# A change to a kernel

A Trainium2 kernel in raw Bass. Each change is traced through the code before it is run; then its result is given, and at the end why.

## The inputs

The reference program's inputs, by name, type and shape:

~~~text
dense_ctx: float32 [512, 16]
ids: int32 [512, 32]
tbl_0: float32 [1000, 64]
tbl_1: float32 [1250, 64]
tbl_2: float32 [1250, 64]
tbl_3: float32 [1250, 64]
tbl_4: float32 [1000, 64]
tbl_5: float32 [1250, 64]
tbl_6: float32 [125000, 64]
tbl_7: float32 [12500, 64]
tbl_8: float32 [1250, 64]
tbl_9: float32 [1000, 64]
tbl_10: float32 [12500, 64]
tbl_11: float32 [1250, 64]
tbl_12: float32 [1000, 64]
tbl_13: float32 [1000, 64]
tbl_14: float32 [1250, 64]
tbl_15: float32 [1250, 64]
tbl_16: float32 [1000, 64]
tbl_17: float32 [1250, 64]
tbl_18: float32 [1250, 64]
tbl_19: float32 [1250, 64]
tbl_20: float32 [1250, 64]
tbl_21: float32 [1000, 64]
tbl_22: float32 [1250, 64]
tbl_23: float32 [125000, 64]
tbl_24: float32 [12500, 64]
tbl_25: float32 [125000, 64]
tbl_26: float32 [1250, 64]
tbl_27: float32 [1000, 64]
tbl_28: float32 [1250, 64]
tbl_29: float32 [1250, 64]
tbl_30: float32 [1250, 64]
tbl_31: float32 [1250, 64]
W_top1: float32 [512, 512]
b_top1: float32 [512]
W_top2: float32 [512, 256]
b_top2: float32 [256]
W_top3: float32 [256, 1]
L0_rec_kernel: float32 [64, 496, 64]
~~~

## The kernel

This version passes the check below.

~~~python
from contextlib import ExitStack
import numpy as np
import concourse.bass as bass
from concourse import mybir
ALU = mybir.AluOpType
ACT = mybir.ActivationFunctionType
F32 = mybir.dt.float32
F32R = mybir.dt.float32r
I32 = mybir.dt.int32
B, F, E = 512, 32, 64
D1, D2, DENSE = 512, 256, 16
P = 128
BT = B // P
NC = F // 2
NPAIR = F * (F - 1) // 2
ZT = (NPAIR + DENSE) // P
CHUNK_UNITS = 4
CHUNK_BLOCKS = 2 * CHUNK_UNITS
CHUNK = CHUNK_BLOCKS * P
K_SLOTS = 3
SLOTS = 3
PROD_SLOTS = 6
SPLIT_SLOTS = 2
X_SLOTS = 6
SEL_AT = 31
def pair_index(i, j):
    return i * (2 * F - i - 1) // 2 + j - i - 1
def make_blocks():
    blocks = []
    for j in range(2, F):
        blocks += [(a, j) for a in range(j // 2)]
        if j % 4 == 3:
            blocks += [(j // 2 - 1, j - 2), (j // 2, j)]
    return [block for n in range(0, len(blocks), 2) for block in sorted(blocks[n:n + 2])]
def block_pairs(a, j):
    return [(i, j) for i in (2 * a, 2 * a + 1) if i < j]
def place_rows(blocks):
    room = [[32] * 4 for _ in range(ZT)]
    room[ZT - 1][3] -= DENSE
    tile, odd, places, rows = 0, None, [], np.full(NPAIR + DENSE, -1, np.int64)
    for a, j in blocks:
        pairs = block_pairs(a, j)
        if not any(room[tile]):
            tile += 1
        quad = int(np.argmax(room[tile])) if len(pairs) == 2 or odd is None else odd
        if len(pairs) == 1:
            odd = quad if odd is None else None
        full = 32 - (DENSE if (tile, quad) == (ZT - 1, 3) else 0)
        at = full - room[tile][quad]
        room[tile][quad] -= len(pairs)
        assert room[tile][quad] >= 0
        for k, (i, j) in enumerate(pairs):
            rows[tile * P + 32 * quad + at + k] = pair_index(i, j)
        places.append((tile, quad, at, at == 0, room[tile][quad] == 0))
    rows[rows < 0] = NPAIR + np.arange(DENSE)
    return places, rows
BLOCKS = make_blocks()
PLACES, Z_ROWS = place_rows(BLOCKS)
NU = len(BLOCKS) // 2
N_CHUNKS = NU // CHUNK_UNITS
Z_CLOSES = [max(n for n, p in enumerate(PLACES) if p[0] == t) for t in range(ZT)]
Z_SIGNALS = sorted(set(Z_CLOSES) | set(range(3, 2 * NU, 4)))
Z_ROWS_LAST = P - DENSE
ALONE_UNTIL = 12
GROUPS = [(f,) for f in range(1, ALONE_UNTIL)] + [(f, f + 1) for f in range(ALONE_UNTIL, F, 2)]
def group_of(f):
    return next(g for g, fields in enumerate(GROUPS) if f in fields)
def z_signal(block):
    return 1 + sum(n < block for n in Z_SIGNALS)
def make_steps():
    lat, first, row = 0.2, 5.0, 1.06
    unit_t, sum_t, turn_t, mult_t, klo_t, khi_t, pool_t = 0.88, 1.0, 0.43, 1.2, 1.15, 1.05, 2.4
    arrive = [first + row * BT * (f + 1) for f in range(F)]
    pool_free = arrive[-1]
    pe = act = dve = pool = 0.0
    steps, on_pool = [], []
    split_end, hl_turned, hl_out, xt_out, klo_end = [], [], [], [], []
    unit_end, mult_end, sums_end, slot_free = [], [], [], []
    hl_of = {f: g for g, fields in enumerate(GROUPS) for f in fields}
    def split(g):
        nonlocal act, dve
        free = hl_turned[g - SPLIT_SLOTS] if g >= SPLIT_SLOTS else 0.0
        act = max(act, arrive[GROUPS[g][-1]], free + lat) + 0.2 + 0.21 * len(GROUPS[g])
        dve = max(dve, act + lat) + 0.1 + 0.27 * len(GROUPS[g])
        split_end.append(dve)
        steps.append(("split", g))
    def ksplit(m):
        nonlocal act, dve, pool
        free = unit_end[CHUNK_UNITS * (m - K_SLOTS + 1) - 1] if m >= K_SLOTS else 0.0
        act = max(act, free + lat, 6.0 + 3 * m) + khi_t
        if act > pool_free:
            pool = max(pool, act + lat) + pool_t
            klo_end.append(pool)
            on_pool.append(m)
        else:
            dve = max(dve, act + lat) + klo_t
            klo_end.append(dve)
        steps.append(("ksplit", m))
    def slot():
        return slot_free[-SLOTS] + lat if len(slot_free) >= SLOTS else 0.0
    for m in range(K_SLOTS):
        ksplit(m)
    while len(sums_end) < NU // 2 - 1:
        options = []
        g, c, u, v = len(hl_out), len(xt_out), len(unit_end), len(sums_end)
        if g < len(split_end):
            options.append((max(pe, split_end[g] + lat, slot()), 0, "hl"))
        if c < NC:
            at = max(arrive[2 * c + 1], xt_out[-1] + lat if c else 0.0)
            options.append((max(pe, at), 1, "xt"))
        if u < NU:
            pair = BLOCKS[2 * u:2 * u + 2]
            groups = [hl_of[j] for _, j in pair]
            enough = u < PROD_SLOTS or len(sums_end) > (u - PROD_SLOTS) // 2
            if max(groups) < g and max(a for a, _ in pair) < c and enough:
                at = max(hl_out[k] for k in groups) + lat
                options.append((max(pe, at, slot(), klo_end[u // CHUNK_UNITS] + lat), 2, "unit"))
        if 2 * v + 2 <= u and v < NU // 2 - 1:
            options.append((max(pe, mult_end[2 * v + 1] + lat), 3, "sum"))
        soon = min(options)[0] if options else 1e9
        if len(split_end) < len(GROUPS):
            g = len(split_end)
            if arrive[GROUPS[g][-1]] <= soon and (g < SPLIT_SLOTS or g - SPLIT_SLOTS < len(hl_turned)):
                split(g)
                continue
        at, _, what = min(options)
        if what == "hl":
            g = len(hl_out)
            pe = at + turn_t * len(GROUPS[g])
            hl_turned.append(pe)
            act = max(act, pe + lat) + 0.15 + 0.43 * len(GROUPS[g])
            hl_out.append(act)
            slot_free.append(act)
            steps.append(("hl", g))
        if what == "xt":
            pe = at + turn_t
            act = max(act, pe + lat) + 0.58
            xt_out.append(act)
            steps.append(("xt", len(xt_out) - 1))
        if what == "unit":
            pe = at + unit_t
            unit_end.append(pe)
            dve = max(dve, pe + lat, xt_out[max(a for a, _ in pair)] + lat) + mult_t
            mult_end.append(dve)
            slot_free.append(dve)
            steps.append(("unit", u))
            m = (u + 1) // CHUNK_UNITS + K_SLOTS - 1
            if (u + 1) % CHUNK_UNITS == 0 and m < N_CHUNKS:
                ksplit(m)
        if what == "sum":
            pe = at + sum_t
            sums_end.append(pe)
            steps.append(("sum", v))
            for t in range(ZT - 1):
                if 4 * v <= Z_CLOSES[t] < 4 * v + 4:
                    act = max(act, pe + lat) + 0.6
                    pe = max(pe, act + lat)
    return steps, on_pool[0]
STEPS, POOL_FIRST = make_steps()
SLOT_USERS = [step for step in STEPS if step[0] in ("hl", "unit")]
SLOT_OF = {step: n % SLOTS for n, step in enumerate(SLOT_USERS)}
LAST_SLOT = SLOT_OF["unit", NU - 1]
TOWER_SLOTS = [(LAST_SLOT + 1) % SLOTS, (LAST_SLOT + 2) % SLOTS]
def selectors():
    s = np.zeros((P, 2, 64), np.float32)
    s[:E, :, SEL_AT] = 1
    s[E:, 0, SEL_AT + 1] = 1
    return s
def build(nc, ids, tables, kblocks, dense_t, w1, b1, w2, b2, w3, ident, sel, y):
    with ExitStack() as ctx:
        def sb(name, shape, dt=F32):
            return ctx.enter_context(nc.sbuf_tensor(name, shape, dt))
        def sem(name):
            return ctx.enter_context(nc.semaphore(name))
        ids_sb = sb("ids_sb", [P, F, BT], I32)
        ident_sb = sb("ident_sb", [P, P])
        sel_sb = sb("sel_sb", [P, 2, 64])
        x_nat = sb("x_nat", [P, X_SLOTS, BT, 2, E])
        x_parts = sb("x_parts", [P, SPLIT_SLOTS, BT, 2, 2, E], F32R)
        x_t = sb("x_t", [P, NC, B])
        x_hl = sb("x_hl", [P, F, B], F32R)
        k_raw = sb("k_raw", [P, K_SLOTS, CHUNK])
        k_hi = sb("k_hi", [P, K_SLOTS, CHUNK], F32R)
        k_lo = sb("k_lo", [P, K_SLOTS, CHUNK], F32R)
        prod = sb("prod", [P, PROD_SLOTS, 2, B])
        z_t = sb("z_t", [P, ZT, B])
        w1_sb = sb("w1_sb", [P, ZT, D1])
        w2_sb = sb("w2_sb", [P, D1 // P, D2])
        w3_sb = sb("w3_sb", [P, D2 // P])
        b1_sb = sb("b1_sb", [P, D1 // P])
        b2_sb = sb("b2_sb", [P, D2 // P])
        h1_t = k_raw[:, 0:2, :].rearrange("p s (n b) -> p (s n) b", b=B)
        h2_t = k_raw[:, 2, :].rearrange("p (n b) -> p n b", b=B)
        y_sb = sb("y_sb", [1, B])
        t_ps = ctx.enter_context(nc.psum_tensor("t_ps", [P, 2 * SLOTS, B], F32))
        z_ps = ctx.enter_context(nc.psum_tensor("z_ps", [P, B], F32))
        turn_ps = ctx.enter_context(nc.psum_tensor("turn_ps", [P, BT, P], F32))
        def h1_ps(n):
            return t_ps[:, 2 * TOWER_SLOTS[n // 2] + n % 2, :]
        def h2_ps(n):
            return t_ps[:, 2 * LAST_SLOT + n, :]
        ids_in = sem("ids_in")
        consts_in = sem("consts_in")
        tower_in = sem("tower_in")
        dense_in = sem("dense_in")
        gathered = [sem(f"gathered{f}") for f in range(F)]
        k_in = [sem(f"k_in{s}") for s in range(K_SLOTS)]
        x_hi_done = sem("x_hi_done")
        x_lo_done = sem("x_lo_done")
        hl_turned = sem("hl_turned")
        hl_out = sem("hl_out")
        xt_turned = sem("xt_turned")
        xt_out = sem("xt_out")
        k_hi_done = sem("k_hi_done")
        k_lo_dve = sem("k_lo_dve")
        k_lo_pool = sem("k_lo_pool")
        units_done = sem("units_done")
        prod_done = sem("prod_done")
        z_summed = sem("z_summed")
        z_out = sem("z_out")
        h1_ps_done = sem("h1_ps_done")
        h1_act = sem("h1_act")
        h1_dve = sem("h1_dve")
        h2_ps_done = sem("h2_ps_done")
        h2_act = sem("h2_act")
        h2_dve = sem("h2_dve")
        y_ps_done = sem("y_ps_done")
        y_done = sem("y_done")
        y_stored = sem("y_stored")
        block = ctx.enter_context(nc.Block())
        def wait_k_lo(eng, m):
            if m < POOL_FIRST:
                eng.wait_ge(k_lo_dve, m + 1)
            else:
                eng.wait_ge(k_lo_pool, m - POOL_FIRST + 1)
        def parts_of(g):
            first, n = GROUPS[g][0], len(GROUPS[g])
            parts = x_parts[:, g % SPLIT_SLOTS, :, 0:n, :, :]
            rows = x_nat[:, (first // 2) % X_SLOTS, :, first % 2:first % 2 + n, :]
            return parts, rows
        @block.sync
        def _(sp):
            sp.dma_start(ids_sb[:, :, :], ids).then_inc(ids_in, 16)
            sp.dma_start(ident_sb[:, :], ident).then_inc(consts_in, 16)
            sp.dma_start(sel_sb[:, :, :], sel).then_inc(consts_in, 16)
            for m in range(N_CHUNKS):
                s = m % K_SLOTS
                if m >= K_SLOTS:
                    wait_k_lo(sp, m - K_SLOTS)
                for half in range(2):
                    sp.dma_start(k_raw[half * E:(half + 1) * E, s, :],
                                 kblocks[:, m * CHUNK:(m + 1) * CHUNK]).then_inc(k_in[s], 16)
                if m == 2 * K_SLOTS:
                    sp.dma_start(w1_sb[:, :, :], w1).then_inc(tower_in, 16)
                    sp.dma_start(w2_sb[:, :, :], w2).then_inc(tower_in, 16)
                    sp.dma_start(w3_sb[:, :], w3).then_inc(tower_in, 16)
                    sp.dma_start(b1_sb[:, :], b1).then_inc(tower_in, 16)
                    sp.dma_start(b2_sb[:, :], b2).then_inc(tower_in, 16)
                    sp.dma_start(z_t[P - DENSE:P, ZT - 1, :], dense_t).then_inc(dense_in, 16)
            sp.wait_ge(y_done, 1)
            sp.dma_start(y, y_sb[:, :]).then_inc(y_stored, 16)
            sp.wait_ge(y_stored, 16)
        @block.gpsimd
        def _(pool):
            pool.wait_ge(ids_in, 16)
            for f in range(F):
                c = f // 2
                if f % 2 == 0 and c >= X_SLOTS:
                    old = 2 * (c - X_SLOTS) + 1
                    pool.wait_ge(x_lo_done, 1 + group_of(old))
                    pool.wait_ge(xt_turned, c - X_SLOTS + 1)
                for bt in range(BT):
                    pool.indirect_dma_start(
                        x_nat[:, c % X_SLOTS, bt, f % 2, :], None, tables[f],
                        bass.IndirectOffsetOnAxis(ap=ids_sb[:, f, bt:bt + 1], axis=0),
                    ).then_inc(gathered[f], 16)
            for m in range(POOL_FIRST, N_CHUNKS):
                s = m % K_SLOTS
                pool.wait_ge(k_hi_done, m + 1)
                pool.wait_ge(units_done, CHUNK_UNITS * (m - K_SLOTS + 1))
                nc.gpsimd.tensor_tensor(k_lo[:, s, :], k_raw[:, s, :], k_hi[:, s, :].bitcast(F32),
                                        ALU.subtract).then_inc(k_lo_pool, 1)
        @block.scalar
        def _(act):
            for what, n in STEPS:
                if what == "ksplit":
                    s = n % K_SLOTS
                    act.wait_ge(k_in[s], 32 * (n // K_SLOTS + 1))
                    if n >= K_SLOTS:
                        act.wait_ge(units_done, CHUNK_UNITS * (n - K_SLOTS + 1))
                    nc.scalar.activation(k_hi[:, s, :], k_raw[:, s, :], ACT.Copy).then_inc(k_hi_done, 1)
                if what == "split":
                    for f in GROUPS[n]:
                        act.wait_ge(gathered[f], 16 * BT)
                    if n >= SPLIT_SLOTS:
                        act.wait_ge(hl_turned, n - SPLIT_SLOTS + 1)
                    parts, rows = parts_of(n)
                    nc.scalar.activation(parts[:, :, :, 0, :], rows, ACT.Copy).then_inc(x_hi_done, 1)
                if what == "hl":
                    first, size, s = GROUPS[n][0], len(GROUPS[n]), SLOT_OF[what, n]
                    act.wait_ge(hl_turned, n + 1)
                    nc.scalar.activation(x_hl[:, first:first + size, :], t_ps[:, 2 * s:2 * s + size, :],
                                         ACT.Copy).then_inc(hl_out, 1)
                if what == "xt":
                    act.wait_ge(xt_turned, n + 1)
                    nc.scalar.activation(x_t[:, n, :], turn_ps[:, :, :].rearrange("p t b -> p (t b)"),
                                         ACT.Copy).then_inc(xt_out, 1)
                if what == "sum":
                    for t in range(ZT - 1):
                        if 4 * n <= Z_CLOSES[t] < 4 * n + 4:
                            act.wait_ge(z_summed, z_signal(Z_CLOSES[t]))
                            nc.scalar.activation(z_t[:, t, :], z_ps[:, :], ACT.Copy).then_inc(z_out, 1)
            act.wait_ge(z_summed, z_signal(Z_CLOSES[ZT - 1]))
            nc.scalar.activation(z_t[0:Z_ROWS_LAST, ZT - 1, :], z_ps[0:Z_ROWS_LAST, :],
                                 ACT.Copy).then_inc(z_out, 1)
            for n in range(0, D1 // P, 2):
                act.wait_ge(h1_ps_done, n + 1)
                act.wait_ge(tower_in, 16 * 5)
                nc.scalar.activation(h1_t[:, n, :], h1_ps(n), ACT.Relu,
                                     bias=b1_sb[:, n:n + 1]).then_inc(h1_act, 1)
            act.wait_ge(h2_ps_done, 1)
            nc.scalar.activation(h2_t[:, 0, :], h2_ps(0), ACT.Relu,
                                 bias=b2_sb[:, 0:1]).then_inc(h2_act, 1)
        @block.vector
        def _(dve):
            for what, n in STEPS:
                if what == "split":
                    dve.wait_ge(x_hi_done, n + 1)
                    parts, rows = parts_of(n)
                    nc.vector.tensor_tensor(parts[:, :, :, 1, :], rows, parts[:, :, :, 0, :].bitcast(F32),
                                            ALU.subtract).then_inc(x_lo_done, 1)
                if what == "ksplit" and n < POOL_FIRST:
                    s = n % K_SLOTS
                    dve.wait_ge(k_hi_done, n + 1)
                    if n >= K_SLOTS:
                        dve.wait_ge(units_done, CHUNK_UNITS * (n - K_SLOTS + 1))
                    nc.vector.tensor_tensor(k_lo[:, s, :], k_raw[:, s, :], k_hi[:, s, :].bitcast(F32),
                                            ALU.subtract).then_inc(k_lo_dve, 1)
                if what == "unit":
                    s, a, a2 = SLOT_OF[what, n], BLOCKS[2 * n][0], BLOCKS[2 * n + 1][0]
                    if a == a2:
                        by = x_t[:, a:a + 1, :].to_broadcast([P, 2, B])
                    else:
                        by = x_t[:, a:a2 + 1:a2 - a, :]
                    dve.wait_ge(units_done, n + 1)
                    dve.wait_ge(xt_out, max(a, a2) + 1)
                    if n >= PROD_SLOTS:
                        dve.wait_ge(z_summed, z_signal(2 * (n - PROD_SLOTS) + 1))
                    nc.vector.tensor_tensor(prod[:, n % PROD_SLOTS, :, :], t_ps[:, 2 * s:2 * s + 2, :],
                                            by, ALU.mult).then_inc(prod_done, 1)
            for k, n in enumerate(range(1, D1 // P, 2)):
                dve.wait_ge(h1_ps_done, n + 1)
                dve.wait_ge(tower_in, 16 * 5)
                nc.vector.tensor_scalar(h1_t[:, n, :], h1_ps(n), b1_sb[:, n:n + 1], 0.0,
                                        ALU.add, ALU.max).then_inc(h1_dve, 1)
            dve.wait_ge(h2_ps_done, 2)
            nc.vector.tensor_scalar(h2_t[:, 1, :], h2_ps(1), b2_sb[:, 1:2], 0.0,
                                    ALU.add, ALU.max).then_inc(h2_dve, 1)
            dve.wait_ge(y_ps_done, 1)
            nc.vector.tensor_copy(y_sb[:, :], z_ps[0:1, :]).then_inc(y_done, 1)
        @block.tensor
        def _(pe):
            def wait_slot(step):
                use = SLOT_USERS.index(step)
                if use >= SLOTS:
                    what, n = SLOT_USERS[use - SLOTS]
                    if what == "hl":
                        pe.wait_ge(hl_out, n + 1)
                    else:
                        pe.wait_ge(prod_done, n + 1)
                return SLOT_OF[step]
            def turn_hl(g):
                s = wait_slot(("hl", g))
                pe.wait_ge(x_lo_done, g + 1)
                parts, _ = parts_of(g)
                for k in range(len(GROUPS[g])):
                    for bt in range(BT):
                        last = nc.tensor.transpose(
                            t_ps[:, 2 * s + k, bt * P:(bt + 1) * P],
                            parts[:, bt, k, :, :].bitcast(F32).rearrange("p h e -> p (h e)"), ident_sb[:, :])
                last.then_inc(hl_turned, 1)
            def turn_xt(c):
                for f in (2 * c, 2 * c + 1):
                    pe.wait_ge(gathered[f], 16 * BT)
                if c:
                    pe.wait_ge(xt_out, c)
                for bt in range(BT):
                    last = nc.tensor.transpose(turn_ps[:, bt, :],
                                               x_nat[:, c % X_SLOTS, bt, :, :].rearrange("p a e -> p (a e)"),
                                               ident_sb[:, :])
                last.then_inc(xt_turned, 1)
            def products(u):
                s = wait_slot(("unit", u))
                m = u // CHUNK_UNITS
                if u % CHUNK_UNITS == 0:
                    wait_k_lo(pe, m)
                for q in range(2):
                    at = ((2 * u + q) % CHUNK_BLOCKS) * P
                    j = BLOCKS[2 * u + q][1]
                    pe.wait_ge(hl_out, group_of(j) + 1)
                    for k, part in enumerate((k_hi, k_lo)):
                        last = nc.tensor.matmul(t_ps[:, 2 * s + q, :], part[:, m % K_SLOTS, at:at + P],
                                                x_hl[:, j, :], start=(k == 0), stop=(k == 1))
                last.then_inc(units_done, 1)
            def sums(v):
                pe.wait_ge(prod_done, 2 * v + 2)
                for n in range(4 * v, 4 * v + 4):
                    tile, quad, at, first, final = PLACES[n]
                    lone = int(len(block_pairs(*BLOCKS[n])) == 1)
                    if tile and n == Z_CLOSES[tile - 1] + 1:
                        pe.wait_ge(z_out, tile)
                    last = nc.tensor.matmul(z_ps[32 * quad:32 * quad + 32, :],
                                            sel_sb[:, lone, SEL_AT - at:SEL_AT - at + 32],
                                            prod[:, (n // 2) % PROD_SLOTS, n % 2, :],
                                            start=first, stop=final)
                    if n in Z_SIGNALS:
                        last.then_inc(z_summed, 1)
            def tower1(t):
                pe.wait_ge(z_out, t + 1)
                for n in range(D1 // P):
                    last = nc.tensor.matmul(h1_ps(n), w1_sb[:, t, n * P:(n + 1) * P], z_t[:, t, :],
                                            start=(t == 0), stop=(t == ZT - 1))
                    if t == ZT - 1:
                        last.then_inc(h1_ps_done, 1)
            pe.wait_ge(consts_in, 32)
            for what, n in STEPS:
                if what == "hl":
                    turn_hl(n)
                if what == "xt":
                    turn_xt(n)
                if what == "unit":
                    products(n)
                if what == "sum":
                    sums(n)
            pe.wait_ge(tower_in, 16 * 5)
            pe.wait_ge(dense_in, 16)
            pe.wait_ge(prod_done, NU - 1)
            for t in range(ZT - 1):
                tower1(t)
            sums(NU // 2 - 1)
            tower1(ZT - 1)
            for t in range(D1 // P):
                if t % 2 == 0:
                    pe.wait_ge(h1_act, t // 2 + 1)
                else:
                    pe.wait_ge(h1_dve, t // 2 + 1)
                for n in range(D2 // P):
                    last = nc.tensor.matmul(h2_ps(n), w2_sb[:, t, n * P:(n + 1) * P],
                                            h1_t[:, t, :], start=(t == 0), stop=(t == D1 // P - 1))
                    if t == D1 // P - 1:
                        last.then_inc(h2_ps_done, 1)
            pe.wait_ge(h2_act, 1)
            nc.tensor.matmul(z_ps[0:1, :], w3_sb[:, 0:1], h2_t[:, 0, :], start=True, stop=False)
            pe.wait_ge(h2_dve, 1)
            nc.tensor.matmul(z_ps[0:1, :], w3_sb[:, 1:2], h2_t[:, 1, :], start=False,
                             stop=True).then_inc(y_ps_done, 1)
def lay_out(inputs):
    f32 = np.float32
    k = np.asarray(inputs["L0_rec_kernel"])
    blocks = np.zeros((E, 2 * NU, 2, E), f32)
    for n in range(2 * NU):
        for h, (i, j) in enumerate(block_pairs(*BLOCKS[n])):
            blocks[:, n, h, :] = k[:, pair_index(i, j), :]
    rows = lambda w, t: np.ascontiguousarray(w.reshape(t, P, -1).transpose(1, 0, 2))
    out = {
        "ids": np.ascontiguousarray(np.asarray(inputs["ids"]).reshape(BT, P, F).transpose(1, 2, 0)),
        "kblocks": blocks.reshape(E, 2 * NU * P),
        "dense_t": np.ascontiguousarray(np.asarray(inputs["dense_ctx"]).T),
        "w1": rows(np.asarray(inputs["W_top1"])[Z_ROWS], ZT),
        "b1": np.ascontiguousarray(np.asarray(inputs["b_top1"]).reshape(D1 // P, P).T),
        "w2": rows(np.asarray(inputs["W_top2"]), D1 // P),
        "b2": np.ascontiguousarray(np.asarray(inputs["b_top2"]).reshape(D2 // P, P).T),
        "w3": np.ascontiguousarray(np.asarray(inputs["W_top3"]).reshape(D2 // P, P).T),
        "ident": np.eye(P, dtype=f32),
        "sel": selectors(),
    }
    for f in range(F):
        out[f"tbl_{f}"] = np.ascontiguousarray(inputs[f"tbl_{f}"])
    return out
def kernel(**inputs):
    import concourse.bacc as bacc
    from concourse.bass_utils import run_bass_kernel_spmd
    arrays = lay_out(inputs)
    nc = bacc.Bacc("TRN2", target_bir_lowering=False, num_devices=1)
    ap = {name: nc.dram_tensor(name, a.shape, mybir.dt.from_np(a.dtype), kind="ExternalInput").ap()
          for name, a in arrays.items()}
    y = nc.dram_tensor("y", (1, B), F32, kind="ExternalOutput").ap()
    build(nc, ap["ids"], [ap[f"tbl_{f}"] for f in range(F)], ap["kblocks"], ap["dense_t"], ap["w1"],
          ap["b1"], ap["w2"], ap["b2"], ap["w3"], ap["ident"], ap["sel"], y)
    result = run_bass_kernel_spmd(nc, [arrays], core_ids=[0])
    return result.results[0]["y"].reshape(B, 1)
~~~

## The check

Each version is built for the chip and then run in the instruction-level simulator with its race detector on. The run must end, and the outputs must be finite and agree with the reference within bounds. A version can fail by a data race, a semaphore race, a deadlock, NaN or inf, wrong values, a read of memory that it has not written, or a refusal by the build. The simulator fills memory that was never written with NaN and refuses most reads of bytes that still belong to an earlier tile.

## Change 1, to the kernel above

~~~diff
--- before.py
+++ after.py
@@ -21,6 +21,7 @@
 SLOTS = 3
 PROD_SLOTS = 6
 SPLIT_SLOTS = 2
+MOVE_SLOTS = 2
 X_SLOTS = 6
 SEL_AT = 31
 def pair_index(i, j):
@@ -61,34 +62,36 @@
 Z_CLOSES = [max(n for n, p in enumerate(PLACES) if p[0] == t) for t in range(ZT)]
 Z_SIGNALS = sorted(set(Z_CLOSES) | set(range(3, 2 * NU, 4)))
 Z_ROWS_LAST = P - DENSE
-ALONE_UNTIL = 12
-GROUPS = [(f,) for f in range(1, ALONE_UNTIL)] + [(f, f + 1) for f in range(ALONE_UNTIL, F, 2)]
-def group_of(f):
-    return next(g for g, fields in enumerate(GROUPS) if f in fields)
+TURNED = range(1, 12)
+MOVED = range(TURNED.stop // 2, NC)
 def z_signal(block):
     return 1 + sum(n < block for n in Z_SIGNALS)
 def make_steps():
-    lat, first, row = 0.2, 5.0, 1.06
+    lat, row, arrival = 0.2, 1.06, 2.0
     unit_t, sum_t, turn_t, mult_t, klo_t, khi_t, pool_t = 0.88, 1.0, 0.43, 1.2, 1.15, 1.05, 2.4
-    arrive = [first + row * BT * (f + 1) for f in range(F)]
-    pool_free = arrive[-1]
-    pe = act = dve = pool = 0.0
+    pool_from = 75.0
+    pe = act = dve = 0.0
+    pool = 3.5
     steps, on_pool = [], []
-    split_end, hl_turned, hl_out, xt_out, klo_end = [], [], [], [], []
+    arrive, split_end, hl_turned, xt_out, xt_turned, klo_end = [], [], [], [], [], []
     unit_end, mult_end, sums_end, slot_free = [], [], [], []
-    hl_of = {f: g for g, fields in enumerate(GROUPS) for f in fields}
-    def split(g):
-        nonlocal act, dve
-        free = hl_turned[g - SPLIT_SLOTS] if g >= SPLIT_SLOTS else 0.0
-        act = max(act, arrive[GROUPS[g][-1]], free + lat) + 0.2 + 0.21 * len(GROUPS[g])
-        dve = max(dve, act + lat) + 0.1 + 0.27 * len(GROUPS[g])
-        split_end.append(dve)
-        steps.append(("split", g))
+    x_ready = {}
+    def gather():
+        nonlocal pool
+        f = len(arrive)
+        if f % 2 == 0 and f // 2 >= X_SLOTS:
+            pool = max(pool, xt_turned[f // 2 - X_SLOTS])
+        pool += row * BT
+        arrive.append(pool + arrival)
+        steps.append(("gather", f))
+    def can_gather():
+        c = len(arrive) // 2
+        return len(arrive) < F and (c < X_SLOTS or c - X_SLOTS < len(xt_turned))
     def ksplit(m):
         nonlocal act, dve, pool
         free = unit_end[CHUNK_UNITS * (m - K_SLOTS + 1) - 1] if m >= K_SLOTS else 0.0
         act = max(act, free + lat, 6.0 + 3 * m) + khi_t
-        if act > pool_free:
+        if act > pool_from:
             pool = max(pool, act + lat) + pool_t
             klo_end.append(pool)
             on_pool.append(m)
@@ -102,41 +105,52 @@
         ksplit(m)
     while len(sums_end) < NU // 2 - 1:
         options = []
-        g, c, u, v = len(hl_out), len(xt_out), len(unit_end), len(sums_end)
-        if g < len(split_end):
-            options.append((max(pe, split_end[g] + lat, slot()), 0, "hl"))
-        if c < NC:
+        f, c, u, v = len(hl_turned) + 1, len(xt_out), len(unit_end), len(sums_end)
+        if f <= len(split_end):
+            options.append((max(pe, split_end[f - 1] + lat, slot()), 0, "hl"))
+        if c < NC and 2 * c + 1 < len(arrive):
             at = max(arrive[2 * c + 1], xt_out[-1] + lat if c else 0.0)
             options.append((max(pe, at), 1, "xt"))
         if u < NU:
             pair = BLOCKS[2 * u:2 * u + 2]
-            groups = [hl_of[j] for _, j in pair]
             enough = u < PROD_SLOTS or len(sums_end) > (u - PROD_SLOTS) // 2
-            if max(groups) < g and max(a for a, _ in pair) < c and enough:
-                at = max(hl_out[k] for k in groups) + lat
+            if all(j in x_ready for _, j in pair) and max(a for a, _ in pair) < c and enough:
+                at = max(x_ready[j] for _, j in pair) + lat
                 options.append((max(pe, at, slot(), klo_end[u // CHUNK_UNITS] + lat), 2, "unit"))
         if 2 * v + 2 <= u and v < NU // 2 - 1:
             options.append((max(pe, mult_end[2 * v + 1] + lat), 3, "sum"))
         soon = min(options)[0] if options else 1e9
-        if len(split_end) < len(GROUPS):
-            g = len(split_end)
-            if arrive[GROUPS[g][-1]] <= soon and (g < SPLIT_SLOTS or g - SPLIT_SLOTS < len(hl_turned)):
-                split(g)
-                continue
+        if can_gather() and pool < soon + 1.0:
+            gather()
+            continue
+        f = len(split_end) + 1
+        if f in TURNED and f < len(arrive) and arrive[f] <= soon and f - 1 - SPLIT_SLOTS < len(hl_turned):
+            free = hl_turned[f - 1 - SPLIT_SLOTS] if f > SPLIT_SLOTS else 0.0
+            act = max(act, arrive[f], free + lat) + 0.41
+            dve = max(dve, act + lat) + 0.37
+            split_end.append(dve)
+            steps.append(("split", f))
+            continue
         at, _, what = min(options)
         if what == "hl":
-            g = len(hl_out)
-            pe = at + turn_t * len(GROUPS[g])
+            f = len(hl_turned) + 1
+            pe = at + turn_t
             hl_turned.append(pe)
-            act = max(act, pe + lat) + 0.15 + 0.43 * len(GROUPS[g])
-            hl_out.append(act)
+            act = max(act, pe + lat) + 0.58
+            x_ready[f] = act
             slot_free.append(act)
-            steps.append(("hl", g))
+            steps.append(("hl", f))
         if what == "xt":
             pe = at + turn_t
             act = max(act, pe + lat) + 0.58
+            xt_turned.append(pe)
             xt_out.append(act)
-            steps.append(("xt", len(xt_out) - 1))
+            steps.append(("xt", c))
+            if c in MOVED:
+                act += lat + 0.6
+                dve = max(dve, act + lat) + 0.65
+                x_ready[2 * c] = x_ready[2 * c + 1] = dve + 3.0
+                steps.append(("move", c))
         if what == "unit":
             pe = at + unit_t
             unit_end.append(pe)
@@ -151,16 +165,16 @@
             pe = at + sum_t
             sums_end.append(pe)
             steps.append(("sum", v))
-            for t in range(ZT - 1):
-                if 4 * v <= Z_CLOSES[t] < 4 * v + 4:
-                    act = max(act, pe + lat) + 0.6
-                    pe = max(pe, act + lat)
+            if 4 * v <= Z_CLOSES[0] < 4 * v + 4:
+                act = max(act, pe + lat) + 0.6
+                pe = max(pe, act + lat)
     return steps, on_pool[0]
 STEPS, POOL_FIRST = make_steps()
 SLOT_USERS = [step for step in STEPS if step[0] in ("hl", "unit")]
 SLOT_OF = {step: n % SLOTS for n, step in enumerate(SLOT_USERS)}
 LAST_SLOT = SLOT_OF["unit", NU - 1]
 TOWER_SLOTS = [(LAST_SLOT + 1) % SLOTS, (LAST_SLOT + 2) % SLOTS]
+TURN_BANK_TILE = 2
 def selectors():
     s = np.zeros((P, 2, 64), np.float32)
     s[:E, :, SEL_AT] = 1
@@ -176,9 +190,11 @@
         ident_sb = sb("ident_sb", [P, P])
         sel_sb = sb("sel_sb", [P, 2, 64])
         x_nat = sb("x_nat", [P, X_SLOTS, BT, 2, E])
-        x_parts = sb("x_parts", [P, SPLIT_SLOTS, BT, 2, 2, E], F32R)
+        x_parts = sb("x_parts", [P, SPLIT_SLOTS, BT, 2, E], F32R)
         x_t = sb("x_t", [P, NC, B])
         x_hl = sb("x_hl", [P, F, B], F32R)
+        move_hi = sb("move_hi", [P, MOVE_SLOTS, B], F32R)
+        move_lo = sb("move_lo", [P, MOVE_SLOTS, B], F32R)
         k_raw = sb("k_raw", [P, K_SLOTS, CHUNK])
         k_hi = sb("k_hi", [P, K_SLOTS, CHUNK], F32R)
         k_lo = sb("k_lo", [P, K_SLOTS, CHUNK], F32R)
@@ -211,6 +227,9 @@
         hl_out = sem("hl_out")
         xt_turned = sem("xt_turned")
         xt_out = sem("xt_out")
+        move_hi_done = sem("move_hi_done")
+        move_lo_done = sem("move_lo_done")
+        moved = [sem(f"moved{s}") for s in range(MOVE_SLOTS)]
         k_hi_done = sem("k_hi_done")
         k_lo_dve = sem("k_lo_dve")
         k_lo_pool = sem("k_lo_pool")
@@ -233,53 +252,71 @@
                 eng.wait_ge(k_lo_dve, m + 1)
             else:
                 eng.wait_ge(k_lo_pool, m - POOL_FIRST + 1)
-        def parts_of(g):
-            first, n = GROUPS[g][0], len(GROUPS[g])
-            parts = x_parts[:, g % SPLIT_SLOTS, :, 0:n, :, :]
-            rows = x_nat[:, (first // 2) % X_SLOTS, :, first % 2:first % 2 + n, :]
-            return parts, rows
+        def wait_moved(eng, c):
+            k = MOVED.index(c)
+            eng.wait_ge(moved[k % MOVE_SLOTS], 64 * (k // MOVE_SLOTS + 1))
+        def z_bank(t):
+            if t == TURN_BANK_TILE:
+                return turn_ps[:, :, :].rearrange("p t b -> p (t b)")
+            return z_ps[:, :]
         @block.sync
         def _(sp):
             sp.dma_start(ids_sb[:, :, :], ids).then_inc(ids_in, 16)
             sp.dma_start(ident_sb[:, :], ident).then_inc(consts_in, 16)
             sp.dma_start(sel_sb[:, :, :], sel).then_inc(consts_in, 16)
-            for m in range(N_CHUNKS):
+            def load_k(m):
                 s = m % K_SLOTS
                 if m >= K_SLOTS:
                     wait_k_lo(sp, m - K_SLOTS)
                 for half in range(2):
                     sp.dma_start(k_raw[half * E:(half + 1) * E, s, :],
                                  kblocks[:, m * CHUNK:(m + 1) * CHUNK]).then_inc(k_in[s], 16)
-                if m == 2 * K_SLOTS:
-                    sp.dma_start(w1_sb[:, :, :], w1).then_inc(tower_in, 16)
-                    sp.dma_start(w2_sb[:, :, :], w2).then_inc(tower_in, 16)
-                    sp.dma_start(w3_sb[:, :], w3).then_inc(tower_in, 16)
-                    sp.dma_start(b1_sb[:, :], b1).then_inc(tower_in, 16)
-                    sp.dma_start(b2_sb[:, :], b2).then_inc(tower_in, 16)
-                    sp.dma_start(z_t[P - DENSE:P, ZT - 1, :], dense_t).then_inc(dense_in, 16)
+            def load_tower():
+                sp.dma_start(w1_sb[:, :, :], w1).then_inc(tower_in, 16)
+                sp.dma_start(w2_sb[:, :, :], w2).then_inc(tower_in, 16)
+                sp.dma_start(w3_sb[:, :], w3).then_inc(tower_in, 16)
+                sp.dma_start(b1_sb[:, :], b1).then_inc(tower_in, 16)
+                sp.dma_start(b2_sb[:, :], b2).then_inc(tower_in, 16)
+                sp.dma_start(z_t[P - DENSE:P, ZT - 1, :], dense_t).then_inc(dense_in, 16)
+            for m in range(K_SLOTS):
+                load_k(m)
+            for what, n in STEPS:
+                if what == "ksplit" and n + K_SLOTS < N_CHUNKS:
+                    load_k(n + K_SLOTS)
+                if what == "ksplit" and n == 2 * K_SLOTS:
+                    load_tower()
+                if what == "move":
+                    s = MOVED.index(n) % MOVE_SLOTS
+                    sp.wait_ge(move_lo_done, MOVED.index(n) + 1)
+                    for parity in range(2):
+                        src = slice(parity * E, (parity + 1) * E)
+                        for dst, part in ((slice(0, E), move_hi), (slice(E, P), move_lo)):
+                            sp.dma_start(x_hl[dst, 2 * n + parity, :].bitcast(F32),
+                                         part[src, s, :].bitcast(F32)).then_inc(moved[s], 16)
             sp.wait_ge(y_done, 1)
             sp.dma_start(y, y_sb[:, :]).then_inc(y_stored, 16)
             sp.wait_ge(y_stored, 16)
         @block.gpsimd
         def _(pool):
             pool.wait_ge(ids_in, 16)
-            for f in range(F):
-                c = f // 2
-                if f % 2 == 0 and c >= X_SLOTS:
-                    old = 2 * (c - X_SLOTS) + 1
-                    pool.wait_ge(x_lo_done, 1 + group_of(old))
-                    pool.wait_ge(xt_turned, c - X_SLOTS + 1)
-                for bt in range(BT):
-                    pool.indirect_dma_start(
-                        x_nat[:, c % X_SLOTS, bt, f % 2, :], None, tables[f],
-                        bass.IndirectOffsetOnAxis(ap=ids_sb[:, f, bt:bt + 1], axis=0),
-                    ).then_inc(gathered[f], 16)
-            for m in range(POOL_FIRST, N_CHUNKS):
-                s = m % K_SLOTS
-                pool.wait_ge(k_hi_done, m + 1)
-                pool.wait_ge(units_done, CHUNK_UNITS * (m - K_SLOTS + 1))
-                nc.gpsimd.tensor_tensor(k_lo[:, s, :], k_raw[:, s, :], k_hi[:, s, :].bitcast(F32),
-                                        ALU.subtract).then_inc(k_lo_pool, 1)
+            for what, n in STEPS:
+                if what == "gather":
+                    f, c = n, n // 2
+                    if f % 2 == 0 and c >= X_SLOTS:
+                        pool.wait_ge(xt_turned, c - X_SLOTS + 1)
+                        if 2 * (c - X_SLOTS) + 1 in TURNED:
+                            pool.wait_ge(x_lo_done, 2 * (c - X_SLOTS) + 1)
+                    for bt in range(BT):
+                        pool.indirect_dma_start(
+                            x_nat[:, c % X_SLOTS, bt, f % 2, :], None, tables[f],
+                            bass.IndirectOffsetOnAxis(ap=ids_sb[:, f, bt:bt + 1], axis=0),
+                        ).then_inc(gathered[f], 16)
+                if what == "ksplit" and n >= POOL_FIRST:
+                    s = n % K_SLOTS
+                    pool.wait_ge(k_hi_done, n + 1)
+                    pool.wait_ge(units_done, CHUNK_UNITS * (n - K_SLOTS + 1))
+                    nc.gpsimd.tensor_tensor(k_lo[:, s, :], k_raw[:, s, :], k_hi[:, s, :].bitcast(F32),
+                                            ALU.subtract).then_inc(k_lo_pool, 1)
         @block.scalar
         def _(act):
             for what, n in STEPS:
@@ -290,26 +327,31 @@
                         act.wait_ge(units_done, CHUNK_UNITS * (n - K_SLOTS + 1))
                     nc.scalar.activation(k_hi[:, s, :], k_raw[:, s, :], ACT.Copy).then_inc(k_hi_done, 1)
                 if what == "split":
-                    for f in GROUPS[n]:
-                        act.wait_ge(gathered[f], 16 * BT)
-                    if n >= SPLIT_SLOTS:
-                        act.wait_ge(hl_turned, n - SPLIT_SLOTS + 1)
-                    parts, rows = parts_of(n)
-                    nc.scalar.activation(parts[:, :, :, 0, :], rows, ACT.Copy).then_inc(x_hi_done, 1)
+                    act.wait_ge(gathered[n], 16 * BT)
+                    if n > SPLIT_SLOTS:
+                        act.wait_ge(hl_turned, n - SPLIT_SLOTS)
+                    nc.scalar.activation(x_parts[:, n % SPLIT_SLOTS, :, 0, :],
+                                         x_nat[:, (n // 2) % X_SLOTS, :, n % 2, :],
+                                         ACT.Copy).then_inc(x_hi_done, 1)
                 if what == "hl":
-                    first, size, s = GROUPS[n][0], len(GROUPS[n]), SLOT_OF[what, n]
-                    act.wait_ge(hl_turned, n + 1)
-                    nc.scalar.activation(x_hl[:, first:first + size, :], t_ps[:, 2 * s:2 * s + size, :],
+                    act.wait_ge(hl_turned, n)
+                    nc.scalar.activation(x_hl[:, n, :], t_ps[:, 2 * SLOT_OF[what, n], :],
                                          ACT.Copy).then_inc(hl_out, 1)
                 if what == "xt":
                     act.wait_ge(xt_turned, n + 1)
                     nc.scalar.activation(x_t[:, n, :], turn_ps[:, :, :].rearrange("p t b -> p (t b)"),
                                          ACT.Copy).then_inc(xt_out, 1)
+                if what == "move":
+                    act.wait_ge(xt_out, n + 1)
+                    if n - MOVE_SLOTS in MOVED:
+                        wait_moved(act, n - MOVE_SLOTS)
+                    nc.scalar.activation(move_hi[:, MOVED.index(n) % MOVE_SLOTS, :], x_t[:, n, :],
+                                         ACT.Copy).then_inc(move_hi_done, 1)
                 if what == "sum":
                     for t in range(ZT - 1):
                         if 4 * n <= Z_CLOSES[t] < 4 * n + 4:
                             act.wait_ge(z_summed, z_signal(Z_CLOSES[t]))
-                            nc.scalar.activation(z_t[:, t, :], z_ps[:, :], ACT.Copy).then_inc(z_out, 1)
+                            nc.scalar.activation(z_t[:, t, :], z_bank(t), ACT.Copy).then_inc(z_out, 1)
             act.wait_ge(z_summed, z_signal(Z_CLOSES[ZT - 1]))
             nc.scalar.activation(z_t[0:Z_ROWS_LAST, ZT - 1, :], z_ps[0:Z_ROWS_LAST, :],
                                  ACT.Copy).then_inc(z_out, 1)
@@ -325,10 +367,16 @@
         def _(dve):
             for what, n in STEPS:
                 if what == "split":
-                    dve.wait_ge(x_hi_done, n + 1)
-                    parts, rows = parts_of(n)
-                    nc.vector.tensor_tensor(parts[:, :, :, 1, :], rows, parts[:, :, :, 0, :].bitcast(F32),
+                    dve.wait_ge(x_hi_done, n)
+                    parts = x_parts[:, n % SPLIT_SLOTS, :, :, :]
+                    nc.vector.tensor_tensor(parts[:, :, 1, :], x_nat[:, (n // 2) % X_SLOTS, :, n % 2, :],
+                                            parts[:, :, 0, :].bitcast(F32),
                                             ALU.subtract).then_inc(x_lo_done, 1)
+                if what == "move":
+                    s = MOVED.index(n) % MOVE_SLOTS
+                    dve.wait_ge(move_hi_done, MOVED.index(n) + 1)
+                    nc.vector.tensor_tensor(move_lo[:, s, :], x_t[:, n, :], move_hi[:, s, :].bitcast(F32),
+                                            ALU.subtract).then_inc(move_lo_done, 1)
                 if what == "ksplit" and n < POOL_FIRST:
                     s = n % K_SLOTS
                     dve.wait_ge(k_hi_done, n + 1)
@@ -365,19 +413,17 @@
                 if use >= SLOTS:
                     what, n = SLOT_USERS[use - SLOTS]
                     if what == "hl":
-                        pe.wait_ge(hl_out, n + 1)
+                        pe.wait_ge(hl_out, n)
                     else:
                         pe.wait_ge(prod_done, n + 1)
                 return SLOT_OF[step]
-            def turn_hl(g):
-                s = wait_slot(("hl", g))
-                pe.wait_ge(x_lo_done, g + 1)
-                parts, _ = parts_of(g)
-                for k in range(len(GROUPS[g])):
-                    for bt in range(BT):
-                        last = nc.tensor.transpose(
-                            t_ps[:, 2 * s + k, bt * P:(bt + 1) * P],
-                            parts[:, bt, k, :, :].bitcast(F32).rearrange("p h e -> p (h e)"), ident_sb[:, :])
+            def turn_hl(f):
+                s = wait_slot(("hl", f))
+                pe.wait_ge(x_lo_done, f)
+                for bt in range(BT):
+                    part = x_parts[:, f % SPLIT_SLOTS, bt, :, :].bitcast(F32)
+                    last = nc.tensor.transpose(t_ps[:, 2 * s, bt * P:(bt + 1) * P],
+                                               part.rearrange("p h e -> p (h e)"), ident_sb[:, :])
                 last.then_inc(hl_turned, 1)
             def turn_xt(c):
                 for f in (2 * c, 2 * c + 1):
@@ -397,7 +443,10 @@
                 for q in range(2):
                     at = ((2 * u + q) % CHUNK_BLOCKS) * P
                     j = BLOCKS[2 * u + q][1]
-                    pe.wait_ge(hl_out, group_of(j) + 1)
+                    if j in TURNED:
+                        pe.wait_ge(hl_out, j)
+                    else:
+                        wait_moved(pe, j // 2)
                     for k, part in enumerate((k_hi, k_lo)):
                         last = nc.tensor.matmul(t_ps[:, 2 * s + q, :], part[:, m % K_SLOTS, at:at + P],
                                                 x_hl[:, j, :], start=(k == 0), stop=(k == 1))
@@ -407,9 +456,12 @@
                 for n in range(4 * v, 4 * v + 4):
                     tile, quad, at, first, final = PLACES[n]
                     lone = int(len(block_pairs(*BLOCKS[n])) == 1)
-                    if tile and n == Z_CLOSES[tile - 1] + 1:
-                        pe.wait_ge(z_out, tile)
-                    last = nc.tensor.matmul(z_ps[32 * quad:32 * quad + 32, :],
+                    if tile == TURN_BANK_TILE and n == Z_CLOSES[tile - 1] + 1:
+                        pe.wait_ge(xt_out, NC)
+                    elif tile and n == Z_CLOSES[tile - 1] + 1:
+                        before = tile - 2 if tile == TURN_BANK_TILE + 1 else tile - 1
+                        pe.wait_ge(z_out, before + 1)
+                    last = nc.tensor.matmul(z_bank(tile)[32 * quad:32 * quad + 32, :],
                                             sel_sb[:, lone, SEL_AT - at:SEL_AT - at + 32],
                                             prod[:, (n // 2) % PROD_SLOTS, n % 2, :],
                                             start=first, stop=final)
~~~

### Trace

1. Hunks in order.
 - Constants: `MOVE_SLOTS = 2`. `GROUPS` and `group_of` go; `TURNED = range(1, 12)` and `MOVED = range(6, 16)` come in.
 - `make_steps`: gathers become steps, `pool_from = 75.0`, splits are per field, a "move" step follows "xt", and the tile stall is kept for `Z_CLOSES[0]` only.
 - `TURN_BANK_TILE = 2`: tile 2 of z is summed in `turn_ps`.
 - Buffers: `x_parts` halves, and `move_hi`, `move_lo` are new. Semaphores `move_hi_done`, `move_lo_done`, `moved[0..1]` are new.
 - Sync: walks STEPS, loading chunks n+3 and doing four DMAs per move.
 - Pool: gathers and k_lo in STEPS order.
 - Scalar and Vector: per-field split, move, `z_bank(t)`.
 - Tensor: per-field turn, `wait_moved`, and a new wait `pe.wait_ge(xt_out, NC)` before tile 2.

2. Space. In bytes per partition: ids, ident and sel 1536; x_nat 12288; x_parts 4096; x_t 32768; x_hl 65536; move 8192; k buffers 36864; prod 24576; z_t 8192; w1 8192; w2 4096; small vectors 32; y_sb 2048. The total is 208416, against about 212992 usable (the Trainium skill's SBUF page: 224 minus 16 KiB). It fits even with padding of the small vectors. PSUM is still 6 + 1 + 1 = 8 banks.

3. Split ring. Field 1 uses slot 1, field 2 slot 0, field 3 slot 1 after `act.wait_ge(hl_turned, n - SPLIT_SLOTS)` = 1. Field 11 waits for 9. Vector waits `x_hi_done` n and PE waits `x_lo_done` f; each counter starts with field 1, so counts equal field numbers. The ring is sound.

4. Move. For c = 6, k = 0, s = 0: ACT waits xt_out 7, writes move_hi; DVE waits move_hi_done 1, writes move_lo; SP waits move_lo_done 1 and issues four DMAs, +64 on moved[0]. For c = 8, k = 2, ACT first waits moved[0] at 64, so no increments of two trips mix. c = 15 is k = 9, slot 1, total 320. All waits are for the full count, as the DMA page requires. Halves: x_t partitions 0..63 hold field 2c and 64..127 field 2c+1; hi goes to x_hl 0..63 and lo to 64..127, the layout that `(h e)` gave. Both DMA sides are bitcast to F32, so no cast is asked of HWDGE. Whether a builder check objects to float32r operands delivered by such a copy, the Trainium skill does not say.

5. x_nat reuse. Field 12 overwrites chunk slot 0 after xt_turned 1 and x_lo_done 1; field 22 after xt_turned 6 and x_lo_done 11; field 24 after xt_turned 7 only, since fields 12 and 13 are read by PE alone. This is covered.

6. K chunks. SP loads 3 chunks, then chunk n+3 at step ksplit n after k_lo of n. Chunks run 0..31, and `n + K_SLOTS < N_CHUNKS` stops at n = 28. The tower load comes at n = 6. k_lo completion implies k_hi has read k_raw. Nothing is lost.

7. Bank sharing. Tile 2 in `turn_ps` must follow the last turn through that bank, and `pe.wait_ge(xt_out, NC)` demands 16. Question: is `turn_xt(15)` before that wait in PE's own program? Nothing in `make_steps` ties "sum" to the xt count: its option is only `2 * v + 2 <= u and v < NU // 2 - 1`. The order must therefore be computed.

8. Where tile 2 starts. Blocks by groups of four j: 4, 12, 20, 28, 36, 44, 52, 60, cumulative 4, 16, 36, 64, 100, 144, 196, 256. Pairs after 100 blocks: 20*19/2 = 190. Tiles 0 and 1 take 256 pairs, so 66 more, or 33 full blocks: blocks 100..132. The lone blocks of this group are 142 and 143, so none intervenes. `Z_CLOSES[1]` = 132 and tile 2 begins at block 133, in sum v = 33, needing units 66 and 67. Those blocks have j = 23 (j = 20, 21 take 100..119, j = 22 takes 120..130). By data alone, sum 33 needs fields up to 23, not field 31.

9. When xt 15 can enter STEPS. It needs `arrive[31]`. Pool starts at 3.5 and spends 4.24 per field, so with no k work arrival is 3.5 + 135.7 + 2 = 141.2. Once act passes 75, each ksplit adds 2.4 to the same pool clock.

10. When sum 33 enters. Field 11 arrives near 56.4, and units 0..17 (36 blocks, j up to 11) are over by about 65. Unit 18 needs j = 12; field 13 arrives at 64.9, and turn, move and the 3.0 make it ready near 71. From there PE pays 0.88 a unit plus 0.5 for its share of a sum, about 1.38; DVE at 1.2 keeps up. Unit 60 (j = 22) could come near 129. By then about nine ksplits have delayed Pool by 22, so fields 22 and 23 arrive near 129 and are ready near 134. Units 60..67 then end near 145. The unit option wins ties over sum, but `enough` holds its lead to about six units, so sum 33 falls by about 150.

11. Pool at 150. Some twelve ksplits have cost about 29. Gathered fields are about (151 - 3.5 - 29) / 4.24 = 28, while the gather condition `pool < soon + 1.0` allows no long lead. Field 31 arrives near 170. The gap is some 15 to 20 units of model time, larger than the error of this hand estimate. Slower PE progress would narrow it, but no resource examined shows such a slowdown: k_lo is prepared two chunks ahead, and ACT is light.

12. Consequence. In STEPS, ("sum", 33) precedes ("xt", 15). PE reaches block 133 and executes `pe.wait_ge(xt_out, NC)`. The sixteenth increment comes from ACT's xt 15, which waits `xt_turned` 16, which PE issues only in `turn_xt(15)`, behind the blocked wait. TensorE's stream is in order and its reorder window only advances LDWEIGHTS, so the cycle is closed.

13. Remaining places. Tile 3 waits z_out 2, which is tile 1 leaving `z_ps`; this is right. ACT's evacuation uses `z_bank(t)`, matching the writer. Tower waits z_out t + 1 hold in order. The y matmul uses z_ps after tile 3 has left it, through h1 and h2. The earlier steps show no race before block 133.

14. Weighing. Splits, moves and rings close. The fault is the wait for all sixteen turns placed before sums that the schedule puts ahead of the last turns. It does not depend on simulator timing, only on the fixed STEPS order, so it would recur on every run. The uncertainty is the hand-run model and the float32r copy. The forecast is a hang with PE waiting on `xt_out`.

Verdict before the run: it deadlocks (chance of passing: 15 in 100).

### Result

The version deadlocked.

~~~text
DeadlockException: Deadlock detected!
simulate(): machine quiescent with 18 timeline(s) still parked — deadlock:
  Core 0: PE waits for ACT, ACT waits for PE.
  Core 0: PE is stuck at I-2327 (Matmult, kernel.py:464): xt_out (Sem144) is 13 and must be >= 16. ACT I-853 (Activation, kernel.py:342) would add 1, but comes 5 instructions after I-845, where ACT is stuck; 2 more instructions would add to it.
  Core 0: ACT is stuck at I-845 (Activation, kernel.py:328): units_done (Sem152) is 71 and must be >= 72. PE I-2336 (Matmult, kernel.py:451) would add 1, but comes 7 instructions after I-2327, where PE is stuck; 56 more instructions would add to it.
  Core 0: DVE is stuck at I-1245 (EventSemaphore, just before kernel.py:397): units_done (Sem152) is 71 and must be >= 72. PE I-2336 (Matmult, kernel.py:451) would add 1, but comes 7 instructions after I-2327, where PE is stuck; 56 more instructions would add to it.
  Core 0: PL is stuck at I-585 (EventSemaphore, just before kernel.py:318): k_hi_done (Sem149) is 20 and must be >= 21. ACT I-845 (Activation, kernel.py:328) would add 1, but ACT is stuck at it; 11 more instructions would add to it.
  Core 0: SP is stuck at I-163 (DMACopy, kernel.py:
~~~

## Trying a fix

Steps 7 to 12 found this fault: `("sum", 33)` precedes `("xt", 15)`. PE at I-2327 holds `xt_out` at 13 against 16. ACT and DVE need `units_done` 72, at 71, from PE I-2336 behind that wait. The `sum` option must require all NC turns first.

~~~diff
--- before.py
+++ after.py
@@ -65,4 +65,5 @@
 TURNED = range(1, 12)
 MOVED = range(TURNED.stop // 2, NC)
+TURN_BANK_TILE = 2
 def z_signal(block):
     return 1 + sum(n < block for n in Z_SIGNALS)
@@ -118,5 +119,6 @@
                 at = max(x_ready[j] for _, j in pair) + lat
                 options.append((max(pe, at, slot(), klo_end[u // CHUNK_UNITS] + lat), 2, "unit"))
-        if 2 * v + 2 <= u and v < NU // 2 - 1:
+        bank_free = c == NC or 4 * v + 3 <= Z_CLOSES[TURN_BANK_TILE - 1]
+        if 2 * v + 2 <= u and v < NU // 2 - 1 and bank_free:
             options.append((max(pe, mult_end[2 * v + 1] + lat), 3, "sum"))
         soon = min(options)[0] if options else 1e9
@@ -175,5 +177,4 @@
 LAST_SLOT = SLOT_OF["unit", NU - 1]
 TOWER_SLOTS = [(LAST_SLOT + 1) % SLOTS, (LAST_SLOT + 2) % SLOTS]
-TURN_BANK_TILE = 2
 def selectors():
     s = np.zeros((P, 2, 64), np.float32)
~~~

Sum 33 now enters `STEPS` only once all sixteen xt steps stand before it. Units may lead up to unit 71, whose `prod` slot needs only sum 32; gathers and turns need no later sum, so `make_steps` still ends. The constant moves above its first use. Space is unchanged. Code after block 132, and the moved halves in the final values, have not yet been checked by a completed run, but their waits trace correctly. Chance of passing: 85 in 100.

The patched version passed the check.

The run confirms the new order and the values in the simulator; it was not run on a chip. The patch cures the fault. "The `sum` option must require all NC turns first" is too wide: sums 0 to 32 write only `z_ps`, so they need only the turns that their own products use. The patch holds back the whole of sum 33, so block 132, which still goes to `z_ps`, now follows the last turns too. `can_gather` likewise leaves Pool's `x_lo_done` wait untied to its split step, which deserves a guard.

## Why change 1 failed

The deciding rule is in the code: each engine meets its waits in `STEPS` order, so no increment that a wait needs may depend on an instruction behind that wait in the same engine's list. The TensorE page lets only LDWEIGHTS move ahead, so a chip would hang too. Before the change every tile was summed in `z_ps`, and each tile after the first waited for that bank on `z_out` alone, counted from earlier tiles; `turn_ps` served only the turns.

The trace in hindsight. Steps 7 and 12 decided it, and step 8's recount holds: 190 pairs before block 100, then 33 blocks. Step 7's "Nothing" is too wide: through its units a sum does need some turns, and field 23, ready only after `("xt", 11)`, puts twelve xt steps before sum 33, but not sixteen. Step 8's range for j = 22 is wrong at its end: `sorted` puts (0, 23) at block 130 and (10, 22) at block 131, which changes nothing for sum 33. Steps 10 and 11 rested on a hand estimate of the time model; the first run bears out the order they gave, but not their times. Step 12 closed the cycle through `xt_turned`, while the message reports it through `units_done`; both follow from the code.

Step 4's doubt about the float32r copy is settled for this check by the patched version, which built, ran and gave right values. The build also bears out that step 2's buffers fit.

To carry over. When a buffer is lent to a second use behind a wait for all of its first users, and a planner fixes the engine order, compute whether any increment which that wait needs depends, directly or through another engine, on a step behind the wait in the waiting engine's own list. Data needs alone do not force it.
